# Macaron block: routed slot feed-forward, layer norms and causal attention

A Trainium2 kernel in raw Bass, and a series of changes to it. Each change is traced through the code, then its result is given.

The kernel keeps all 16 row tiles of the activations in `X` and runs a routed feed-forward step, a layer norm, eight groups of four-head causal attention and a second feed-forward step, with engines ordered only by named semaphores. In `ffn`, the vector engine normalises row tiles into `hbuf`, the tensor engine transposes them through `TR`, the scalar and vector engines split them into `XTh` and `XTl`, and `route` picks slots from the score banks. In attention, each slot (batch and head) writes four causal score tiles into the three banks of `SC`; their sign is reversed, so the vector engine takes a minimum and Exp runs with `scale=-1.0`. An identity matmul adds 1e30 above the diagonal of each tile's last 128 columns, so that Exp gives zero there. `s_sc`, `d_min` and `a_exp` each rise three times per slot and pass a score bank from the tensor engine to the vector engine, to the scalar engine and back.

## The inputs

The reference program's inputs, by name, type and shape:

~~~text
L0_attn_x: float32 [4, 512, 512]
L0_attn_Wq: float32 [512, 4096]
L0_attn_Wk: float32 [512, 1024]
L0_attn_Wv: float32 [512, 1024]
L0_attn_Wo: float32 [4096, 512]
L0_attn_bo: float32 [512]
L0_ffn_Wq: float32 [64, 512]
L0_ffn_Wr: float32 [48, 64]
L0_ffn_aux_keys: float32 [128, 64]
L0_ffn_aux_values: float32 [128, 512]
L0_ffn_Wvd: float32 [32, 512]
L0_ffn_Wvu: float32 [512, 32]
L0_ffn_Wu1: float32 [128, 512]
L0_ffn_bu1: float32 [128]
L0_ffn_Wu2: float32 [1, 128]
L0_ffn_bu2: float32 [1]
L0_ffn_gate_w1: float32 []
L0_ffn_gate_bias: float32 []
L0_ffn_log_rel: float32 [128]
~~~

## The kernel

This version passes the check below. Parts that the changes do not touch are left out, as marked.

~~~python
from contextlib import ExitStack
import concourse.bass as bass
from concourse import mybir
ALU = mybir.AluOpType
ACT = mybir.ActivationFunctionType
F32 = mybir.dt.float32
BF16 = mybir.dt.bfloat16
F16 = mybir.dt.float16
AX_X = mybir.AxisListType.X
P = 128
B, T, C = 4, 512, 512
NT = B * T // P
TB = T // P
CC = C // P
G, HG, D = 8, 4, 128
SCALE = float(D) ** -0.5
BOT, RDIM, NSLOT, VB = 64, 48, 128, 32
EPS = 1e-5
TAU_LOW, TAU_HIGH, EARLY_EXIT = 0.5, 2.0, 0.05
PSCALE = 1024.0
MASKED = 1e30
SELECTED = -3e38
SOFF = [896, 1024, 512, 0]
SBANKS = [[3], [2, 0], [1]]
TOFF = [0, 512, 896, 1152]
NP_ = 1280
PIECES = ["K", "Q0", "Q1", "V", "Q2", "Q3"]
NPC = len(PIECES)
def macaron_kernel(nc: bass.Bass, x, wqkv, wo, bo, cosq, sinq, cosk, sink,
# ... lines 30 to 32 left out
    with ctx:
        def sb(name, shape, dt):
            return ctx.enter_context(nc.sbuf_tensor(name, shape, dt))
        def pb(name, shape, dt):
            return ctx.enter_context(nc.psum_tensor(name, shape, dt))
        def sem(name):
            return ctx.enter_context(nc.semaphore(name))
        X = sb("X", [P, NT, C], F32)
# ... lines 41 to 50 left out
        kTh, kTl = sb("kTh", [P, 2, T], BF16), sb("kTl", [P, 2, T], F16)
        vh, vl = sb("vh", [P, 2, TB, D], BF16), sb("vl", [P, 2, TB, D], F16)
        qTh, qTl = sb("qTh", [P, HG, T], BF16), sb("qTl", [P, HG, T], F16)
        t1, t2 = sb("t1", [P, NROPE, T], F32), sb("t2", [P, NROPE, T], F32)
        p = sb("p", [P, 2, NP_], F32)
        pTh, pTl = sb("pTh", [P, NP_], F16), sb("pTl", [P, NP_], F16)
        oTh, oTl = sb("oTh", [P, 2, HG, T], BF16), sb("oTl", [P, 2, HG, T], F16)
        mn, rs, ri = sb("mn", [P, 2, TB], F32), sb("rs", [P, 2, TB], F32), sb("ri", [P, 2, TB], F32)
        ident = sb("ident", [P, P], F32)
        identb = sb("identb", [P, P], BF16)
        maskb = sb("maskb", [P, P], BF16)
        ones = sb("ones", [P, P], F32)
        bob = sb("bob", [P, C], F32)
        st = sb("st", [P, NT, 6], F32)
        mv = sb("mv", [P, NT, 2], F32)
        ve, sd, rstd, nw = (sb(n, [P, NT], F32) for n in ("ve", "sd", "rstd", "nw"))
        hbuf = sb("hbuf", [P, 4, C], F32)
        fwq = sb("fwq", [BOT, C], F32)
        fwr, fwrT = sb("fwr", [RDIM, BOT], F32), sb("fwrT", [BOT, RDIM], F32)
        fkeyT = sb("fkeyT", [BOT, NSLOT], F32)
        fvalT, fwvdT = sb("fvalT", [P, CC, NSLOT], F32), sb("fwvdT", [P, CC, VB], F32)
        fwvuT = sb("fwvuT", [VB, C], F32)
        fwu1T = sb("fwu1T", [P, CC, P], F32)
        bu1, wu2T = sb("bu1", [P, 1], F32), sb("wu2T", [P, 1], F32)
        bu2, gw, gb = sb("bu2", [P, 1], F32), sb("gw", [P, 1], F32), sb("gb", [P, 1], F32)
        lrb = sb("lrb", [P, NSLOT], F32)
        rk = sb("rk", [RDIM, NSLOT], F32)
        rmat = sb("rmat", [BOT, NSLOT], F32)
        u1T = sb("u1T", [VB, NSLOT], F32)
        ah, al = sb("ah", [P, CC, 2 * NSLOT], BF16), sb("al", [P, CC, 2 * NSLOT], F16)
        v2h, v2l = sb("v2h", [P, C], BF16), sb("v2l", [P, C], F16)
        uh, ul = sb("uh", [P, CC, P], BF16), sb("ul", [P, CC, P], F16)
        gT = t2
        lv, lsum = sb("lv", [P, NT], F32), sb("lsum", [P, 1], F32)
        gt, gt2, gt3, gate = (sb(n, [P, NT], F32) for n in ("gt", "gt2", "gt3", "gate"))
        rsc = t1[:, 0, :].rearrange("p (t n) -> p t n", t=TB)
        mr = t1[:, 1:3, :].rearrange("p m (t n) -> p m t n", t=TB)
        asc = p[:, :, :].rearrange("p m n -> p (m n)")[:, 0:B * T].rearrange("p (t n) -> p t n", t=NT)
        m8 = sb("m8", [P, TB, 8], F32)
        mnr, sm, gs = sb("mnr", [P, NT], F32), sb("sm", [P, NT], F32), sb("gs", [P, NT], F32)
        xa, xb = sb("xa", [P, NT], F32), sb("xb", [P, NT], F32)
        eTh = pTh[:, 0:2 * T].rearrange("p (m t) -> p m t", m=2)
        eTl = pTl[:, 0:2 * T].rearrange("p (m t) -> p m t", m=2)
        PJ = pb("PJ", [P, 2, T], F32)
        SC = pb("SC", [P, 3, T], F32)
        TR = pb("TR", [P, 2, T], F32)
        PV = pb("PV", [P, T], F32)
        SCf = SC[:, :, :].rearrange("p b n -> p (b n)")
        ld_x = [sem(f"ld_x{i}") for i in range(4)]
        ld_f = sem("ld_f")
        ld_t = sem("ld_t")
# ... lines 102 to 134 left out
        o_add = sem("o_add")
        def turn_bank(i):
            return (TR if i < 2 else PJ)[:, i % 2, :]
        def score_bank(c, j):
            return SC[:, j, :] if c % 2 == 0 else (PJ[:, 1, :], SC[:, 2, :])[j]
        x_v = x.rearrange("(n p) c -> p n c", p=P)
# ... lines 141 to 149 left out
        PROLOGUE = [("K", 0, 0, 0), ("V", 0, 0, 1), ("Q", 0, 0, 1), ("Q", 0, 1, 0)]
        EPILOGUE = [("O", G * B - 1, i, (i + 1) % 2) for i in range(TB)]
        ALL = list(PROLOGUE)
# ... lines 153 to 161 left out
        def rope_index(kind, n, idx, n0):
            if kind == "K":
                return 0 if n0 == 0 else 5 * n - 1
            return 5 * n + (1, 2, 3, 5 if n0 < G * B - 1 else 4)[idx]
# ... lines 166 to 171 left out
        def rep(g, first, last):
            return 0 if first else (G - 1 if last else 3)
# ... lines 174 to 180 left out
        def _(sp):
            fl = [(fwq[:, :], f_wq), (fwr[:, :], f_wr), (fwrT[:, :], f_wrT), (fkeyT[:, :], f_keyT),
                  (fvalT[:, :, :], f_valT.rearrange("(c p) n -> p c n", p=P)),
                  (fwvdT[:, :, :], f_wvdT.rearrange("(c p) n -> p c n", p=P)),
                  (fwvuT[:, :], f_wvuT), (fwu1T[:, :, :], f_wu1T.rearrange("(c p) n -> p c n", p=P)),
                  (bu1[:, :], f_bu1), (wu2T[:, :], f_wu2T),
                  (bu2[:, :], f_bu2.to_broadcast([P, 1])), (gw[:, :], f_gw.to_broadcast([P, 1])),
                  (gb[:, :], f_gb.to_broadcast([P, 1])), (lrb[:, :], f_lr.to_broadcast([P, NSLOT]))]
            assert len(fl) == NFL
            for dst, src in fl:
                sp.dma_start(dst, src).then_inc(ld_f, 16)
            for dst, src in ((bob[:, :], bo.to_broadcast([P, C])), (cq[:, :], cosq), (sq[:, :], sinq),
                             (ck[:, :], cosk), (sk[:, :], sink)):
                sp.dma_start(dst, src).then_inc(ld_t, 16)
            sp.dma_start(wraw[:, :, :, :], wqkv[0]).then_inc(ld_w, 16)
            sp.dma_start(woraw[:, :, :], wo[0]).then_inc(ld_wo, 16)
            def body(g, first, last):
                if not last:
                    sp.wait_ge(w_lo, NPC * g + NPC)
                    sp.dma_start(wraw[:, :, :, :], wqkv[g + 1]).then_inc(ld_w, 16)
                    sp.wait_ge(wo_lo, HG * g + HG)
                    sp.dma_start(woraw[:, :, :], wo[g + 1]).then_inc(ld_wo, 16)
            bodies(sp, body)
            for i in range(4):
                sp.wait_ge(r_xd, NT // 2 + 2 * i + 2)
                sp.wait_ge(r_xp, NT // 2 + 2 * i + 2)
                sp.dma_start(out_v[:, 4 * i:4 * i + 4, :], X[:, 4 * i:4 * i + 4, :]).then_inc(st_out, 16)
            sp.wait_ge(st_out, 64)
        @block.gpsimd
        def _(pool):
            nc.gpsimd.memset(ident[:, :], 0.0)
            nc.gpsimd.memset(identb[:, :], 0.0)
            nc.gpsimd.memset(maskb[:, :], 0.0)
            nc.gpsimd.memset(ones[:, :], 1.0).then_inc(cst0, 1)
            pool.wait_ge(cst0, 1)
            for m in (ident, identb):
                nc.gpsimd.affine_select(out=m[:, :], in_=m[:, :], compare_op=ALU.not_equal, fill=1.0,
                                        base=0, pattern=[[-1, P]], channel_multiplier=1)
            nc.gpsimd.affine_select(out=maskb[:, :], in_=maskb[:, :], compare_op=ALU.is_ge, fill=MASKED,
                                    base=0, pattern=[[-1, P]], channel_multiplier=1).then_inc(cst, 1)
            def ffn(f):
                for c in range(4):
                    pool.wait_ge(r_pen, 4 * f + c + 1)
                    a4 = asc[:, 4 * c:4 * c + 4, :]
                    nc.gpsimd.tensor_tensor(a4, a4, mr[:, c % 2, :, :], ALU.add).then_inc(r_am, 1)
                for n in range(1, NT, 2):
                    pool.wait_ge(r_xa, 8 * f + n // 2 + 1)
                    nc.gpsimd.tensor_tensor(X[:, n, :], X[:, n, :], hbuf[:, n // 2 % 2, :],
                                            ALU.add).then_inc(r_xp, 1)
            ffn(0)
            pool.wait_ge(ld_t, 80)
            for n in range(NT):
                pool.wait_ge(ln_h, NT + n + 1)
                nc.gpsimd.tensor_tensor(X[:, n, :], X[:, n, :], bob[:, :], ALU.add).then_inc(bo_add, 1)
            def w_low(g, k):
                pool.wait_ge(w_hi, NPC * g + k + 1)
                nc.gpsimd.tensor_tensor(wl[:, k, :, :], wraw[:, k, :, :], wh[:, k, :, :],
                                        ALU.subtract).then_inc(w_lo, 1)
            def rope(kind, n, idx, n0, par):
                r = rope_index(kind, n, idx, n0)
                j = rope_index(kind, n0, idx, n0) % NROPE
                pool.wait_ge(rope_mul, r + 1)
                nc.gpsimd.tensor_tensor(t1[:, j, :], t1[:, j, :], t2[:, j, :], ALU.add).then_inc(rope_sum, 1)
                pool.wait_ge(rope_hi, r + 1)
                hi, lo = (qTh[:, idx, :], qTl[:, idx, :]) if kind == "Q" else (kTh[:, par, :], kTl[:, par, :])
                nc.gpsimd.tensor_tensor(lo, t1[:, j, :], hi, ALU.subtract).then_inc(rope_lo, 1)
            for k in range(NPC):
                w_low(0, k)
# ... lines 249 to 251 left out
            def body(g, first, last):
                g0 = rep(g, first, last)
                for b in range(B):
                    for h in range(HG):
                        n, n0 = B * g + b, B * g0 + b
                        if b == 1 and h == 0:
                            for k in range(HG):
                                pool.wait_ge(wo_hi, HG * g + k + 1)
                                nc.gpsimd.tensor_tensor(wol[:, k, :], woraw[:, k, :], woh[:, k, :],
                                                        ALU.subtract).then_inc(wo_lo, 1)
                        qs, rest = tasks_of(n0, h)
                        for kind, m0, idx, _ in qs + rest:
                            if kind in "QK":
                                rope(kind, n + (m0 - n0), idx, m0, m0 % 2)
                        if not last:
                            for k in SPLIT_AT.get((b, h), []):
                                w_low(g + 1, k)
# ... lines 269 to 271 left out
        def _(act):
            for i in range(4):
                act.dma_start(X[:, 4 * i:4 * i + 4, :], x_v[:, 4 * i:4 * i + 4, :]).then_inc(ld_x[i], 16)
            act.wait_ge(ld_f, 16 * NFL)
            nc.scalar.copy(uh[:, :, :], fwu1T[:, :, :]).then_inc(fs_hi, 1)
            for c in range(CC):
                act.wait_ge(fs_pe, 5 + c)
                nc.scalar.copy(ah[:, c, :], PJ[:, c % 2, 0:2 * NSLOT]).then_inc(fs_hi, 1)
            act.wait_ge(fs_pe, 9)
            nc.scalar.copy(v2h[:, :], PV[:, :]).then_inc(fs_hi, 1)
            def roots(k):
                act.wait_ge(ln_v, k + 1)
                nc.scalar.activation(sd[:, :], ve[:, :], ACT.Sqrt).then_inc(ln_sd, 1)
            def layernorm(k):
                roots(k)
                with act.Fori(0, NT // 4) as m:
                    for i in range(4):
                        act.wait_ge(ln_t, NT * k + 4 * m + i + 1)
                        nc.scalar.copy(XTh[:, :, bass.ds(m * 4 * P + i * P, P)],
                                       turn_bank(i).rearrange("p (c t) -> p c t", c=CC)).then_inc(ln_hi, 1)
            def ffn(f):
                k = 2 * f
                def gelu(c):
                    act.wait_ge(u_ps, 4 * f + c + 1)
                    if 4 * f + c >= 2:
                        act.wait_ge(u_l, 4 * f + c - 1)
                    nc.scalar.activation(gT[:, c % 2, :], PJ[:, 0, :], ACT.Gelu_apprx_tanh,
                                         bias=bu1[:, 0:1]).then_inc(u_g, 1)
                roots(k)
                for c in range(4):
                    for n in range(4 * c, 4 * c + 4):
                        act.wait_ge(ln_t, NT * k + n + 1)
                        nc.scalar.copy(XTh[:, :, n * P:(n + 1) * P],
                                       TR[:, n % 2, :].rearrange("p (c t) -> p c t", c=CC)).then_inc(ln_hi, 1)
                        if n == 0:
                            act.wait_ge(x_ab, f + 1)
                        nc.scalar.activation(X[:, n, :], X[:, n, :], ACT.Identity, bias=xb[:, n:n + 1],
                                             scale=xa[:, n:n + 1]).then_inc(x_up, 1)
                    if c:
                        gelu(c - 1)
                gelu(3)
                act.wait_ge(g_lv, 2 * f + 1)
                nc.scalar.activation(lv[:, :], gt[:, :], ACT.Ln, bias=1.0).then_inc(g_lv, 1)
                def exps(c):
                    act.wait_ge(r_mn, 4 * f + c + 1)
                    for n in range(4 * c, 4 * c + 4):
                        ins = nc.scalar.activation(asc[:, n, :], asc[:, n, :], ACT.Exp, bias=mnr[:, n:n + 1],
                                                   scale=-1.0, accum_out=sm[:, n:n + 1])
                    ins.then_inc(r_e, 1)
                exps(0)
                exps(1)
                for j in range(2):
                    act.wait_ge(g_ex, 2 * f + j + 1)
                    nc.scalar.activation(gt2[:, :], gt[:, :], ACT.Exp, scale=-1.0).then_inc(g_exd, 1)
                def turned(c):
                    act.wait_ge(r_t, 4 * f + c + 1)
                    nc.scalar.copy(eTh[:, c % 2, :], TR[:, c % 2, :]).then_inc(r_hi, 1)
                turned(0)
                for c in range(4):
                    if c < 2:
                        exps(c + 2)
                    if c < 3:
                        turned(c + 1)
                    for n in (4 * c + 1, 4 * c + 3):
                        act.wait_ge(r_aux, NT * f + n + 1)
                        act.wait_ge(r_gs, 4 * f + c + 1)
                        if n >= 5:
                            act.wait_ge(r_xp, 8 * f + n // 2 - 1)
                        nc.scalar.activation(hbuf[:, n // 2 % 2, :], PJ[:, 0, :], ACT.Copy,
                                             scale=gs[:, n:n + 1]).then_inc(r_xa, 1)
            ffn(0)
            layernorm(1)
# ... lines 344 to 354 left out
            def value_hi(n, n0, bank):
                act.wait_ge(s_v, n + 1)
                nc.scalar.copy(vh[:, n0 % 2, :, :],
                               PJ[:, bank, :].rearrange("p (a d) -> p a d", a=TB)).then_inc(v_hi, 1)
            def p_hi(s, j):
                act.wait_ge(s_tr, 4 * s + j + 1)
                w = (TB - j) * P
                nc.scalar.copy(pTh[:, TOFF[j]:TOFF[j] + w], TR[:, j % 2, 0:w]).then_inc(tr_hi, 1)
            def out_hi(s, b, h):
                act.wait_ge(s_pv, s + 1)
                nc.scalar.mul(oTh[:, b % 2, h, :], PV[:, :], 1.0 / PSCALE).then_inc(o_hi, 1)
# ... lines 366 to 372 left out
            def body(g, first, last):
                g0 = rep(g, first, last)
                for b in range(B):
                    for h in range(HG):
                        n, n0 = B * g + b, B * g0 + b
                        s = 4 * n + h
                        prev = not (first and b == 0 and h == 0)
                        pb_, ph_ = ((b - 1) % B if h == 0 else b), (h - 1) % HG
                        if prev:
                            p_hi(s - 1, 0)
                            p_hi(s - 1, 1)
                        for k, tiles in enumerate(SBANKS):
                            act.wait_ge(d_min, 3 * s + k + 1)
                            for i in tiles:
                                w = (i + 1) * P
                                ins = nc.scalar.activation(
                                    p[:, h % 2, SOFF[i]:SOFF[i] + w], SCf[:, SOFF[i]:SOFF[i] + w], ACT.Exp,
                                    bias=mn[:, h % 2, i:i + 1], scale=-1.0, accum_out=rs[:, h % 2, i:i + 1])
                            ins.then_inc(a_exp, 1)
                        if prev:
                            p_hi(s - 1, 2)
                            p_hi(s - 1, 3)
                            qs, rest = tasks_of(n0 if h else n0 - 1, ph_)
                            for kind, m0, idx, _ in qs + rest:
                                if kind in "QK":
                                    rope(kind, n + (m0 - n0), idx, m0, m0 % 2)
                        if b == 1 and h == 0:
                            act.wait_ge(ld_wo, 16 * g + 16)
                            if not first:
                                act.wait_ge(s_o, 16 * g)
                            for k in range(HG):
                                nc.scalar.copy(woh[:, k, :], woraw[:, k, :]).then_inc(wo_hi, 1)
                        if prev:
                            out_hi(s - 1, pb_, ph_)
                        for kind, m0, idx, bank in tasks_of(n0, h)[1]:
                            if kind == "V":
                                value_hi(n + (m0 - n0), m0, bank)
                        if not last:
                            for k in SPLIT_AT.get((b, h), []):
                                pc = PIECES[k]
                                reader = {"K": (s_k, 4 * g + 4), "V": (s_v, 4 * g + 4)}.get(
                                    pc, (s_q, 16 * g + 12 + int(pc[1:] or 0) + 1 if pc[0] == "Q" else 0))
                                w_high(g + 1, k, reader)
            bodies(act, body)
            SL = G * B * HG
# ... lines 418 to 422 left out
        def _(dve):
            chain = [0]
            def link(ins):
                chain[0] += 1
                ins.then_inc(dch, 1)
                dve.wait_ge(dch, chain[0])
            def moments(n):
                return nc.vector.bn_stats(st[:, n, :], X[:, n, :]).then_inc(ln_m, 1)
            for n in range(NT):
                if n % 4 == 0:
                    dve.wait_ge(ld_x[n // 4], 16)
                moments(n)
            dve.wait_ge(fs_pe, 1)
            nc.vector.tensor_copy(rk[:, :], PV[0:RDIM, 0:NSLOT]).then_inc(fs_ev, 1)
            dve.wait_ge(fs_pe, 2)
            nc.vector.tensor_copy(rmat[:, :], TR[0:BOT, 0, 0:NSLOT]).then_inc(fs_ev, 1)
            dve.wait_ge(fs_pe, 4)
            nc.vector.tensor_copy(u1T[:, :], SC[0:VB, 0, 0:NSLOT]).then_inc(fs_ev, 1)
            dve.wait_ge(fs_hi, 1)
            nc.vector.tensor_tensor(ul[:, :, :], fwu1T[:, :, :], uh[:, :, :], ALU.subtract).then_inc(fs_lo, 1)
            for c in range(CC):
                dve.wait_ge(fs_hi, c + 2)
                nc.vector.tensor_tensor(al[:, c, :], PJ[:, c % 2, 0:2 * NSLOT], ah[:, c, :],
                                        ALU.subtract).then_inc(fs_lo, 1)
            dve.wait_ge(fs_hi, 6)
            nc.vector.tensor_tensor(v2l[:, :], PV[:, :], v2h[:, :], ALU.subtract).then_inc(fs_lo, 1)
            def statistics(k):
                dve.wait_ge(ln_m, NT * (k + 1))
                for n in range(NT):
                    ins = nc.vector.bn_aggr(mv[:, n, :], st[:, n, :])
                link(ins)
                nc.vector.tensor_scalar_add(ve[:, :], mv[:, :, 1], EPS).then_inc(ln_v, 1)
                dve.wait_ge(ln_sd, k + 1)
                link(nc.vector.reciprocal(rstd[:, :], sd[:, :]))
                link(nc.vector.tensor_tensor(nw[:, :], rstd[:, :], rstd[:, :], ALU.mult))
                link(nc.vector.tensor_tensor(nw[:, :], nw[:, :], ve[:, :], ALU.mult))
                link(nc.vector.tensor_scalar(nw[:, :], nw[:, :], -0.5, 1.5, ALU.mult, ALU.add))
                link(nc.vector.tensor_tensor(rstd[:, :], rstd[:, :], nw[:, :], ALU.mult))
            def layernorm(k):
                statistics(k)
                def normal(n, i):
                    xt = X[:, bass.ds(n, 1), :].rearrange("p a c -> p (a c)")
                    nc.vector.tensor_scalar(hbuf[:, i, :], xt, mv[:, bass.ds(n, 1), 0], rstd[:, bass.ds(n, 1)],
                                            ALU.subtract, ALU.mult).then_inc(ln_h, 1)
                def low(m, i):
                    dve.wait_ge(ln_hi, NT * k + 4 * m + i + 1)
                    cols = bass.ds(m * 4 * P + i * P, P)
                    nc.vector.tensor_tensor(XTl[:, :, cols], turn_bank(i).rearrange("p (c t) -> p c t", c=CC),
                                            XTh[:, :, cols], ALU.subtract).then_inc(ln_lo, 1)
                for n in range(3):
                    normal(n, n)
                with dve.Fori(0, NT // 4 - 1) as m:
                    for i in range(4):
                        normal(m * 4 + i + 3, (i + 3) % 4)
                        low(m, i)
                normal(NT - 1, 3)
                for i in range(4):
                    low(NT // 4 - 1, i)
            def ffn(f):
                k = 2 * f
                statistics(k)
                nc.vector.tensor_scalar(xa[:, :], rstd[:, :], 0.5, 1.0, ALU.mult, ALU.add)
                nc.vector.scalar_tensor_tensor(out=xb[:, :], in0=mv[:, :, 0], scalar=-0.5, in1=rstd[:, :],
                                               op0=ALU.mult, op1=ALU.mult).then_inc(x_ab, 1)
                def normal(n):
                    nc.vector.tensor_scalar(hbuf[:, n % 2, :], X[:, n, :], mv[:, n, 0:1], rstd[:, n:n + 1],
                                            ALU.subtract, ALU.mult).then_inc(ln_h, 1)
                def route(c, step):
                    a4 = asc[:, 4 * c:4 * c + 4, :]
                    if step < 2:
                        bank = score_bank(c, step).rearrange("p (t n) -> p t n", t=2)
                        lr2 = lrb[:, :].unsqueeze(1).to_broadcast([P, 2, NSLOT])
                        ts = slice(2 * step, 2 * step + 2)
                        dve.wait_ge(r_sc, 8 * f + 2 * c + step + 1)
                        nc.vector.scalar_tensor_tensor(out=rsc[:, ts, :], in0=bank[:, :, 0:NSLOT],
                                                       scalar=RDIM ** -0.5, in1=lr2, op0=ALU.mult, op1=ALU.add)
                        nc.vector.scalar_tensor_tensor(out=a4[:, ts, :], in0=bank[:, :, NSLOT:2 * NSLOT],
                                                       scalar=-BOT ** -0.5, in1=lr2, op0=ALU.mult,
                                                       op1=ALU.subtract).then_inc(r_use, 1)
                    if step == 2:
                        dve.wait_ge(r_use, 8 * f + 2 * c + 2)
                        for i in range(TB):
                            ins = nc.vector.max(m8[:, i, :], rsc[:, i, :])
                        link(ins)
                    if step == 3:
                        if c >= 2:
                            dve.wait_ge(r_am, 4 * f + c - 1)
                        for i in range(TB):
                            ins = nc.vector.match_replace(mr[:, c % 2, i, :], m8[:, i, :], rsc[:, i, :], SELECTED)
                        link(ins)
                        nc.vector.tensor_scalar(mr[:, c % 2, :, :], mr[:, c % 2, :, :], 0.99 * SELECTED, MASKED,
                                                ALU.is_gt, ALU.mult).then_inc(r_pen, 1)
                def minima(c):
                    dve.wait_ge(r_am, 4 * f + c + 1)
                    nc.vector.tensor_reduce(mnr[:, 4 * c:4 * c + 4], asc[:, 4 * c:4 * c + 4, :], AX_X,
                                            ALU.min).then_inc(r_mn, 1)
                normal(0)
                for c in range(6):
                    for i in range(4):
                        n = 4 * c + i
                        if n < NT - 1:
                            normal(n + 1)
                        if c >= 2:
                            route(c - 2, i)
                        if n < NT:
                            dve.wait_ge(ln_hi, NT * k + n + 1)
                            nc.vector.tensor_tensor(XTl[:, :, n * P:(n + 1) * P],
                                                    TR[:, n % 2, :].rearrange("p (c t) -> p c t", c=CC),
                                                    XTh[:, :, n * P:(n + 1) * P], ALU.subtract).then_inc(ln_lo, 1)
                    if c == 0:
                        link(nc.vector.reciprocal(gt2[:, :], ve[:, :]))
                        nc.vector.tensor_tensor(gt[:, :], mv[:, :, 1], gt2[:, :], ALU.mult).then_inc(g_lv, 1)
                    if c >= 3:
                        minima(c - 3)
                dve.wait_ge(g_lv, 2 * f + 2)
                nc.vector.reduce_sum(lsum[:, :], lv[:, :], AX_X).then_inc(g_sum, 1)
                minima(3)
                dve.wait_ge(g_ps, f + 1)
                link(nc.vector.tensor_scalar(lsum[:, :], PV[:, NT:NT + 1], 1.0 / (B * T), 1e-6, ALU.mult, ALU.add))
                link(nc.vector.reciprocal(lsum[:, :], lsum[:, :]))
                link(nc.vector.tensor_scalar(gt3[:, :], lv[:, :], lsum[:, 0:1], 0.5, ALU.mult, ALU.mult))
                def sigmoid_from(j):
                    nc.vector.tensor_scalar_max(gt[:, :], gt[:, :], -80.0).then_inc(g_ex, 1)
                    dve.wait_ge(g_exd, 2 * f + j + 1)
                    link(nc.vector.tensor_scalar_add(gt2[:, :], gt2[:, :], 1.0))
                    link(nc.vector.reciprocal(gt2[:, :], gt2[:, :]))
                link(nc.vector.tensor_scalar(gt[:, :], PV[:, 0:NT], bu2[:, 0:1], None, ALU.add))
# ... lines 550 to 560 left out
                dve.wait_ge(x_up, NT * (f + 1))
                def low(c):
                    c4 = slice(4 * c, 4 * c + 4)
                    dve.wait_ge(r_e, 4 * f + c + 1)
                    link(nc.vector.reciprocal(sm[:, c4], sm[:, c4]))
                    nc.vector.tensor_tensor(gs[:, c4], sm[:, c4], gate[:, c4], ALU.mult).then_inc(r_gs, 1)
                    dve.wait_ge(r_hi, 4 * f + c + 1)
                    nc.vector.tensor_tensor(eTl[:, c % 2, :], TR[:, c % 2, :], eTh[:, c % 2, :],
                                            ALU.subtract).then_inc(r_lo, 1)
                def next_moments(c):
                    if f == 0:
# ... lines 572 to 576 left out
                for c in range(4):
# ... lines 578 to 581 left out
                    for n in (4 * c, 4 * c + 2):
                        dve.wait_ge(r_aux, NT * f + n + 1)
                        nc.vector.scalar_tensor_tensor(out=X[:, n, :], in0=SC[:, 2, :], scalar=gs[:, n:n + 1],
                                                       in1=X[:, n, :], op0=ALU.mult, op1=ALU.add).then_inc(r_xd, 1)
                    if c:
                        next_moments(c - 1)
# ... lines 588 to 594 left out
            def rope(kind, n, idx, n0, bank):
# ... lines 596 to 604 left out
                H = P // 2
                nc.vector.tensor_tensor(t1[:, j, :], PJ[:, bank, :], c_[:, :], ALU.mult)
                nc.vector.tensor_tensor(t2[0:H, j, :], PJ[H:P, bank, :], s_[0:H, :], ALU.mult)
                nc.vector.tensor_tensor(t2[H:P, j, :], PJ[0:H, bank, :], s_[H:P, :], ALU.mult).then_inc(rope_mul, 1)
            def value_lo(n, n0, bank):
                dve.wait_ge(v_hi, n + 1)
                nc.vector.tensor_tensor(vl[:, n0 % 2, :, :], PJ[:, bank, :].rearrange("p (a d) -> p a d", a=TB),
                                        vh[:, n0 % 2, :, :], ALU.subtract).then_inc(v_lo, 1)
            def project_add(n, i, b, bank):
                dve.wait_ge(s_o, 4 * n + i + 1)
                xt = X[:, TB * b + i, :]
                nc.vector.tensor_tensor(xt, PJ[:, bank, :], xt, ALU.add).then_inc(o_add, 1)
            def p_lo(s, j):
                dve.wait_ge(tr_hi, 4 * s + j + 1)
                w = (TB - j) * P
                nc.vector.tensor_tensor(pTl[:, TOFF[j]:TOFF[j] + w], TR[:, j % 2, 0:w], pTh[:, TOFF[j]:TOFF[j] + w],
                                        ALU.subtract).then_inc(tr_lo, 1)
            def out_lo(s, b, h):
                dve.wait_ge(o_hi, s + 1)
                nc.vector.scalar_tensor_tensor(out=oTl[:, b % 2, h, :], in0=PV[:, :], scalar=1.0 / PSCALE,
                                               in1=oTh[:, b % 2, h, :], op0=ALU.mult,
                                               op1=ALU.subtract).then_inc(o_lo, 1)
            for kind, n, idx, bank in PROLOGUE:
                if kind in "QK":
# ... lines 629 to 632 left out
            def body(g, first, last):
                g0 = rep(g, first, last)
                for b in range(B):
                    for h in range(HG):
                        n, n0 = B * g + b, B * g0 + b
                        s = 4 * n + h
                        prev = not (first and b == 0 and h == 0)
                        pb_, ph_ = ((b - 1) % B if h == 0 else b), (h - 1) % HG
                        if prev:
                            p_lo(s - 1, 0)
                            p_lo(s - 1, 1)
                        for k, tiles in enumerate(SBANKS):
                            dve.wait_ge(s_sc, 3 * s + k + 1)
                            for i in tiles:
                                w = (i + 1) * P
                                ins = nc.vector.tensor_reduce(mn[:, h % 2, i:i + 1], SCf[:, SOFF[i]:SOFF[i] + w],
                                                              AX_X, ALU.min)
                            ins.then_inc(d_min, 1)
                        if prev:
                            p_lo(s - 1, 2)
                            p_lo(s - 1, 3)
                        dve.wait_ge(a_exp, 3 * s + 3)
                        nc.vector.reciprocal(ri[:, h % 2, :], rs[:, h % 2, :]).then_inc(d_rec, 1)
                        dve.wait_ge(d_rec, s + 1)
                        for i in range(TB - 1, -1, -1):
                            pt = p[:, h % 2, SOFF[i]:SOFF[i] + (i + 1) * P]
                            ins = nc.vector.tensor_scalar(pt, pt, ri[:, h % 2, i:i + 1], PSCALE, ALU.mult, ALU.mult)
                        ins.then_inc(d_norm, 1)
                        qs, rest = tasks_of(n0, h)
# ... lines 662 to 677 left out
            SL = G * B * HG
# ... lines 679 to 688 left out
        def _(pe):
# ... lines 690 to 694 left out
            pe.wait_ge(ld_f, 16 * NFL)
            mm(PV[0:RDIM, 0:NSLOT], fwrT[:, :], fkeyT[:, :], start=True, stop=True).then_inc(fs_pe, 1)
            pe.wait_ge(fs_ev, 1)
            mm(TR[0:BOT, 0, 0:NSLOT], fwr[:, :], rk[:, :], start=True, stop=True).then_inc(fs_pe, 1)
            for c in range(CC):
                ins = mm(SC[0:VB, 0, 0:NSLOT], fwvdT[:, c, :], fvalT[:, c, :], start=c == 0, stop=c == CC - 1)
            ins.then_inc(fs_pe, 2)
            pe.wait_ge(fs_ev, 2)
            for c in range(CC):
# ... lines 704 to 706 left out
                mm(PJ[:, c % 2, NSLOT:2 * NSLOT], fwq[:, c * P:(c + 1) * P], fkeyT[:, :],
                   start=True, stop=True).then_inc(fs_pe, 1)
            pe.wait_ge(fs_ev, 3)
            mm(PV[:, :], u1T[:, :], fwvuT[:, :], start=True, stop=True).then_inc(fs_pe, 1)
            pe.wait_ge(cst, 1)
            def layernorm(k):
                with pe.Fori(0, NT // 4) as m:
                    for i in range(4):
                        pe.wait_ge(ln_h, NT * k + 4 * m + i + 1)
                        pe.wait_ge(ln_lo, NT * k + 4 * m + i - 3)
                        for c in range(CC):
                            ins = nc.tensor.transpose(turn_bank(i)[:, c * P:(c + 1) * P],
                                                      hbuf[:, i, c * P:(c + 1) * P], ident[:, :])
                        ins.then_inc(ln_t, 1)
            def ffn(f):
# ... lines 722 to 738 left out
                def score(c, i):
                    if c >= 2 and i == 0:
                        pe.wait_ge(r_use, 8 * f + 2 * (c - 2) + 2)
                    n = 4 * c + i
                    bank = score_bank(c, i // 2)[:, (i % 2) * 2 * NSLOT:(i % 2 + 1) * 2 * NSLOT]
# ... lines 744 to 747 left out
                    if i % 2:
                        ins.then_inc(r_sc, 1)
                for c in range(5):
                    for i in range(4):
                        n = 4 * c + i
                        if c < 4:
                            pe.wait_ge(ln_h, NT * k + n + 1)
                            if n >= 2:
                                pe.wait_ge(ln_lo, NT * k + n - 1)
                            for j in range(CC):
                                ins = nc.tensor.transpose(TR[:, n % 2, j * P:(j + 1) * P],
                                                          hbuf[:, n % 2, j * P:(j + 1) * P], ident[:, :])
                            ins.then_inc(ln_t, 1)
                        if c and i == 0:
                            if c == 1:
                                pe.wait_ge(fs_lo, 6)
                            pe.wait_ge(ln_lo, NT * k + 4 * c)
                        if c:
                            score(c - 1, i)
# ... lines 767 to 770 left out
                pe.wait_ge(g_sum, f + 1)
                mm(PV[:, NT:NT + 1], ones[:, :], lsum[:, :], start=True, stop=True).then_inc(g_ps, 1)
                def turn(c):
                    pe.wait_ge(r_e, 4 * f + c + 1)
# ... lines 775 to 778 left out
                for c in range(4):
# ... lines 780 to 782 left out
                    for i in range(TB):
# ... lines 784 to 787 left out
                        mm3(PJ[:, 0, :] if n % 2 else SC[:, 2, :], eTh[:, c % 2, ts], eTl[:, c % 2, ts],
                            v2h[:, :], v2l[:, :], True, True).then_inc(r_aux, 1)
            ffn(0)
            layernorm(1)
# ... lines 792 to 802 left out
            def project(kind, n, idx, n0, bank, g):
                b, k = proj(kind, n, idx, n0, bank)
                xs = slice(b * T, (b + 1) * T)
                out_ = PJ[:, bank, :]
                if kind in "QK":
                    pe.wait_ge(w_lo, NPC * g + k + 1)
                    for c in range(CC):
                        ins = mm3(out_, wh[:, k, c, :], wl[:, k, c, :], XTh[:, c, xs], XTl[:, c, xs],
                                  c == 0, c == CC - 1)
                    ins.then_inc(s_q if kind == "Q" else s_k, 1)
                elif kind == "V":
                    pe.wait_ge(w_lo, NPC * g + k + 1)
                    for t in range(TB):
                        ts = slice(b * T + t * P, b * T + (t + 1) * P)
                        for c in range(CC):
                            ins = mm3(out_[:, t * D:(t + 1) * D], XTh[:, c, ts], XTl[:, c, ts],
                                      wh[:, k, c, :], wl[:, k, c, :], c == 0, c == CC - 1)
                    ins.then_inc(s_v, 1)
                else:
                    if idx == 0:
                        pe.wait_ge(o_lo, 4 * n + 4)
                        pe.wait_ge(wo_lo, HG * g + HG)
                    ts = slice(idx * P, (idx + 1) * P)
                    for h in range(HG):
                        ins = mm3(out_, oTh[:, b % 2, h, ts], oTl[:, b % 2, h, ts], woh[:, h, :], wol[:, h, :],
                                  h == 0, h == HG - 1)
                    ins.then_inc(s_o, 1)
            def transposed(s, s0, j):
# ... lines 831 to 834 left out
                else:
                    pe.wait_ge(ln_lo, 2 * NT)
                for i in range(j, TB):
                    ins = nc.tensor.transpose(TR[:, j % 2, (i - j) * P:(i - j + 1) * P],
# ... lines 839 to 851 left out
            def scores(s, s0, n, n0, h):
                pe.wait_ge(rope_lo, rope_index("Q", n, h, n0) + 1)
                for k, tiles in enumerate(SBANKS):
                    if s0 > 0:
                        pe.wait_ge(a_exp, 3 * s + k - 2)
                    for i in tiles:
                        w = (i + 1) * P
                        ts = slice(i * P, w)
                        o = SCf[:, SOFF[i]:SOFF[i] + w]
                        qh, ql, kh, kl = (qTh[:, h, ts], qTl[:, h, ts], kTh[:, n0 % 2, 0:w], kTl[:, n0 % 2, 0:w])
                        mm(o, qh, kh, start=True, stop=False)
                        mm(o, qh, kl, start=False, stop=False)
                        mm(o, ql, kh, start=False, stop=False)
                        ins = mm(SCf[:, SOFF[i] + w - P:SOFF[i] + w], identb[:, :], maskb[:, :],
                                 start=False, stop=True)
                    ins.then_inc(s_sc, 1)
            pe.wait_ge(ln_lo, 2 * NT)
            for kind, n, idx, bank in PROLOGUE:
                if kind == "V":
                    pass
                project(kind, n, idx, n, bank, 0)
            pe.wait_ge(v_lo, 1)
            def body(g, first, last):
                g0 = rep(g, first, last)
                for b in range(B):
                    for h in range(HG):
                        n, n0 = B * g + b, B * g0 + b
                        s, s0 = 4 * n + h, 4 * n0 + h
                        prev = s0 > 0
                        def run(tasks):
                            for kind, m0, idx, bank in tasks:
                                project(kind, n + (m0 - n0), idx, m0, bank, g + (m0 // B - g0))
                        if prev:
                            transposed(s - 1, s0 - 1, 0)
                            transposed(s - 1, s0 - 1, 1)
                        scores(s, s0, n, n0, h)
                        if prev:
                            if h == 1:
                                pe.wait_ge(v_lo, n + 1)
                            attend(s - 1, s0 - 1, 0)
                            transposed(s - 1, s0 - 1, 2)
                            attend(s - 1, s0 - 1, 1)
                            transposed(s - 1, s0 - 1, 3)
                        qs, rest = tasks_of(n0, h)
                        run(qs)
                        if prev:
                            attend(s - 1, s0 - 1, 2)
                            attend(s - 1, s0 - 1, 3)
                        run(rest)
            bodies(pe, body)
            SL = G * B * HG
# ... lines 903 to 913 left out
NROPE = 4
NFL = 14
SPLIT_AT = {(2, 1): [0], (2, 3): [1], (3, 0): [2, 3], (3, 1): [4], (3, 2): [5]}
def kernel(**inputs):
# ... lines 918 to 944 left out
    args = [nc.dram_tensor(f"in_{k}", v.shape, mybir.dt.from_np(v.dtype), kind="ExternalInput").ap()
            for k, v in arrays.items()]
    out = nc.dram_tensor("out_0", (B * T, C), F32, kind="ExternalOutput").ap()
# ... lines 948 to 951 left out
~~~

## The check

Each version is built for the chip and then run in the instruction-level simulator with its race detector on. The run must end, and the outputs must be finite and agree with the reference within bounds. A version can fail by a data race (a PSUM bank conflict among them), a semaphore race, a deadlock, NaN or inf, wrong values, a read of memory that it has not written, or a refusal by the build. The simulator fills memory that was never written with NaN and refuses most reads of bytes that still belong to an earlier tile.

## Change 1, to the kernel above

This one passes the check and is taken as given; a later change starts from it.

~~~diff
--- before.py
+++ after.py
@@ -867,8 +867,6 @@
                     ins.then_inc(s_sc, 1)
             pe.wait_ge(ln_lo, 2 * NT)
             for kind, n, idx, bank in PROLOGUE:
-                if kind == "V":
-                    pass
                 project(kind, n, idx, n, bank, 0)
             pe.wait_ge(v_lo, 1)
             def body(g, first, last):
~~~

## Change 2, on top of change 1

~~~diff
--- before.py
+++ after.py
@@ -57,8 +57,7 @@
         oTh, oTl = sb("oTh", [P, 2, HG, T], BF16), sb("oTl", [P, 2, HG, T], F16)
         mn, rs, ri = sb("mn", [P, 2, TB], F32), sb("rs", [P, 2, TB], F32), sb("ri", [P, 2, TB], F32)
         ident = sb("ident", [P, P], F32)
-        identb = sb("identb", [P, P], BF16)
-        maskb = sb("maskb", [P, P], BF16)
+        mask = sb("mask", [P, T], BF16)
         ones = sb("ones", [P, P], F32)
         bob = sb("bob", [P, C], F32)
         st = sb("st", [P, NT, 6], F32)
@@ -74,9 +73,7 @@
         bu1, wu2T = sb("bu1", [P, 1], F32), sb("wu2T", [P, 1], F32)
         bu2, gw, gb = sb("bu2", [P, 1], F32), sb("gw", [P, 1], F32), sb("gb", [P, 1], F32)
         lrb = sb("lrb", [P, NSLOT], F32)
-        rk = sb("rk", [RDIM, NSLOT], F32)
-        rmat = sb("rmat", [BOT, NSLOT], F32)
-        u1T = sb("u1T", [VB, NSLOT], F32)
+        rk, rmat, u1T = hbuf[0:RDIM, 2, 0:NSLOT], hbuf[0:BOT, 2, NSLOT:2 * NSLOT], hbuf[0:VB, 2, 2 * NSLOT:3 * NSLOT]
         ah, al = sb("ah", [P, CC, 2 * NSLOT], BF16), sb("al", [P, CC, 2 * NSLOT], F16)
         v2h, v2l = sb("v2h", [P, C], BF16), sb("v2l", [P, C], F16)
         uh, ul = sb("uh", [P, CC, P], BF16), sb("ul", [P, CC, P], F16)
@@ -87,6 +84,7 @@
         mr = t1[:, 1:3, :].rearrange("p m (t n) -> p m t n", t=TB)
         asc = p[:, :, :].rearrange("p m n -> p (m n)")[:, 0:B * T].rearrange("p (t n) -> p t n", t=NT)
         m8 = sb("m8", [P, TB, 8], F32)
+        took = sb("took", [P, 3], F32)
         mnr, sm, gs = sb("mnr", [P, NT], F32), sb("sm", [P, NT], F32), sb("gs", [P, NT], F32)
         xa, xb = sb("xa", [P, NT], F32), sb("xb", [P, NT], F32)
         eTh = pTh[:, 0:2 * T].rearrange("p (m t) -> p m t", m=2)
@@ -209,14 +207,12 @@
         @block.gpsimd
         def _(pool):
             nc.gpsimd.memset(ident[:, :], 0.0)
-            nc.gpsimd.memset(identb[:, :], 0.0)
-            nc.gpsimd.memset(maskb[:, :], 0.0)
+            nc.gpsimd.memset(mask[:, :], 0.0)
             nc.gpsimd.memset(ones[:, :], 1.0).then_inc(cst0, 1)
             pool.wait_ge(cst0, 1)
-            for m in (ident, identb):
-                nc.gpsimd.affine_select(out=m[:, :], in_=m[:, :], compare_op=ALU.not_equal, fill=1.0,
-                                        base=0, pattern=[[-1, P]], channel_multiplier=1)
-            nc.gpsimd.affine_select(out=maskb[:, :], in_=maskb[:, :], compare_op=ALU.is_ge, fill=MASKED,
+            nc.gpsimd.affine_select(out=ident[:, :], in_=ident[:, :], compare_op=ALU.not_equal, fill=1.0,
+                                    base=0, pattern=[[-1, P]], channel_multiplier=1)
+            nc.gpsimd.affine_select(out=mask[:, T - P:T], in_=mask[:, T - P:T], compare_op=ALU.is_ge, fill=MASKED,
                                     base=0, pattern=[[-1, P]], channel_multiplier=1).then_inc(cst, 1)
             def ffn(f):
                 for c in range(4):
@@ -643,10 +639,13 @@
                             p_lo(s - 1, 1)
                         for k, tiles in enumerate(SBANKS):
                             dve.wait_ge(s_sc, 3 * s + k + 1)
+                            nc.vector.memset(took[0:1, k:k + 1], 0.0)
                             for i in tiles:
                                 w = (i + 1) * P
-                                ins = nc.vector.tensor_reduce(mn[:, h % 2, i:i + 1], SCf[:, SOFF[i]:SOFF[i] + w],
-                                                              AX_X, ALU.min)
+                                sc = SCf[:, SOFF[i]:SOFF[i] + w]
+                                ins = nc.vector.tensor_tensor_reduce(
+                                    out=sc, in0=sc, in1=mask[:, T - w:T], scale=1.0, scalar=3e38,
+                                    op0=ALU.add, op1=ALU.min, accum_out=mn[:, h % 2, i:i + 1])
                             ins.then_inc(d_min, 1)
                         if prev:
                             p_lo(s - 1, 2)
@@ -861,9 +860,7 @@
                         qh, ql, kh, kl = (qTh[:, h, ts], qTl[:, h, ts], kTh[:, n0 % 2, 0:w], kTl[:, n0 % 2, 0:w])
                         mm(o, qh, kh, start=True, stop=False)
                         mm(o, qh, kl, start=False, stop=False)
-                        mm(o, ql, kh, start=False, stop=False)
-                        ins = mm(SCf[:, SOFF[i] + w - P:SOFF[i] + w], identb[:, :], maskb[:, :],
-                                 start=False, stop=True)
+                        ins = mm(o, ql, kh, start=False, stop=True)
                     ins.then_inc(s_sc, 1)
             pe.wait_ge(ln_lo, 2 * NT)
             for kind, n, idx, bank in PROLOGUE:
~~~

The change moves the causal mask from an identity matmul to an in-place `tensor_tensor_reduce` on `SCf`, adds a memset of `took`, and places `rk`, `rmat` and `u1T` inside `hbuf`. Two things are to be checked: whether each masked write to `SCf` is ordered after its matmuls and before the Exp that reads it, and whether plane 2 of `hbuf` stays unwritten by others until those three are read.

Each bank group of a slot ends with `ins = mm(o, ql, kh, start=False, stop=True)` and `ins.then_inc(s_sc, 1)`. The Trainium skill's TensorE page says matmuls complete in program order, so the count `3 * s + k + 1` covers every product of the group. The reduce then adds `mask[:, T - w:T]`, whose 1e30 entries lie in its last 128 columns, the tile's diagonal block. `d_min` rises on the group's last reduce and the Exp waits for it. `mask` is complete, because the tensor engine passed `pe.wait_ge(cst, 1)` before any score. `took` gets column `k` only; the previous slot's write there is ordered through `d_min`, `a_exp` and `s_sc`.

`rk`, `rmat` and `u1T` take columns 0-127, 128-255 and 256-383 of plane 2. The printed `ffn` code uses planes 0 and 1; after the three setup copies plane 2 is next written by `layernorm`. Before any of that, the vector engine passes `dve.wait_ge(fs_hi, 6)`. The sixth `fs_hi` follows `fs_pe` 9, raised by the matmul that reads `u1T`, the last of the setup, so the three have been read.

Verdict: it passes the check.

Result: the version passed the check.

## Change 3, on top of change 2

~~~diff
--- before.py
+++ after.py
@@ -639,13 +639,10 @@
                             p_lo(s - 1, 1)
                         for k, tiles in enumerate(SBANKS):
                             dve.wait_ge(s_sc, 3 * s + k + 1)
-                            nc.vector.memset(took[0:1, k:k + 1], 0.0)
                             for i in tiles:
                                 w = (i + 1) * P
-                                sc = SCf[:, SOFF[i]:SOFF[i] + w]
-                                ins = nc.vector.tensor_tensor_reduce(
-                                    out=sc, in0=sc, in1=mask[:, T - w:T], scale=1.0, scalar=3e38,
-                                    op0=ALU.add, op1=ALU.min, accum_out=mn[:, h % 2, i:i + 1])
+                                ins = nc.vector.tensor_reduce(mn[:, h % 2, i:i + 1], SCf[:, SOFF[i]:SOFF[i] + w],
+                                                              AX_X, ALU.min)
                             ins.then_inc(d_min, 1)
                         if prev:
                             p_lo(s - 1, 2)
~~~

The change replaces the memset of `took` and the in-place `tensor_tensor_reduce` with a `tensor_reduce` that takes the minimum straight from `SCf`. Two things are to be checked: whether the diagonal block of each score tile carries the causal mask when Exp reads `SCf`, and whether `mn` holds the minimum over the allowed keys of each row when `d_min` is raised.

In the version it starts from, the tensor engine's last product per tile is `ins = mm(o, ql, kh, start=False, stop=True)`, so `SCf` leaves it unmasked. `mask[:, T - w:T]` entered only as `in1` of `tensor_tensor_reduce`, which wrote the sum back with `out=sc`. The new `tensor_reduce` writes `mn` alone, and outside its own setup on GpSimd `mask` has no printed reader left. Tile `i` spans `(i + 1) * P` columns, so its last 128 are keys of the row's own block. Row r of that block keeps 127 - r later keys as ordinary scores when Exp reads them.

`mn` is ready when `d_min` rises, but it is the minimum over all `w` columns, forbidden ones included. As a shift alone this would cancel, since `p` is multiplied by `ri`, the reciprocal of `rs`. The surplus terms do not cancel: `accum_out=rs[:, h % 2, i:i + 1]` sums them and `p` keeps their weights. Only the last row of each block is free of them. All semaphore counts are unchanged, so the run ends with finite outputs that attend to future keys.

Verdict: it gives wrong values.

Result: the version gave wrong values.

~~~text
output 0 (4, 512, 512): relative error 1.185e-01 (under 2e-2 is asked for); farthest at (1, 349, 42): 4.848203182220459 for -18.22880744934082
~~~

## Change 4, to the kernel above

~~~diff
--- before.py
+++ after.py
@@ -74,9 +74,7 @@
         bu1, wu2T = sb("bu1", [P, 1], F32), sb("wu2T", [P, 1], F32)
         bu2, gw, gb = sb("bu2", [P, 1], F32), sb("gw", [P, 1], F32), sb("gb", [P, 1], F32)
         lrb = sb("lrb", [P, NSLOT], F32)
-        rk = sb("rk", [RDIM, NSLOT], F32)
-        rmat = sb("rmat", [BOT, NSLOT], F32)
-        u1T = sb("u1T", [VB, NSLOT], F32)
+        rk, rmat, u1T = hbuf[0:RDIM, 2, 0:NSLOT], hbuf[0:BOT, 2, NSLOT:2 * NSLOT], hbuf[0:VB, 2, 2 * NSLOT:3 * NSLOT]
         ah, al = sb("ah", [P, CC, 2 * NSLOT], BF16), sb("al", [P, CC, 2 * NSLOT], F16)
         v2h, v2l = sb("v2h", [P, C], BF16), sb("v2l", [P, C], F16)
         uh, ul = sb("uh", [P, CC, P], BF16), sb("ul", [P, CC, P], F16)
~~~

The change drops the separate tensors `rk`, `rmat` and `u1T` and makes them slices of plane 2 of `hbuf`. Two things are to be checked: whether every matmul that reads the three slices has finished before `normal` in `layernorm` first writes plane 2 of `hbuf`, and whether the three slices occupy disjoint columns with the partitions and shapes their matmuls and copies expect.

The setup matmuls raise `fs_pe` by 1, 1, 2, four times 1, and finally 1 on `mm(PV[:, :], u1T[:, :], fwvuT[:, :], start=True, stop=True)`, which makes 9. The scalar engine waits for 9 before it copies `v2h`, its sixth `fs_hi`, and the vector engine passes `dve.wait_ge(fs_hi, 6)` before it runs `ffn` or `layernorm`. By the Trainium skill's TensorE page matmuls complete in program order, so 9 covers the earlier setup matmuls too. After the three setup copies plane 2 is next written by `normal(2, 2)` in `layernorm`; the printed writes to `hbuf` in `ffn` go to `n % 2` or `n // 2 % 2`, planes 0 and 1. The readers are therefore done.

`rk` is 48 partitions by columns 0-127, `rmat` 64 by 128-255, `u1T` 32 by 256-383, all inside the 512 columns of a plane and starting at partition 0. These are the shapes of the dropped tensors and of the copies from `PV[0:RDIM, 0:NSLOT]`, `TR[0:BOT, 0, 0:NSLOT]` and `SC[0:VB, 0, 0:NSLOT]`. The dtype stays F32, and no copy overwrites another.

Verdict: it passes the check.

Result: the version passed the check.

## Change 5, to the kernel above

~~~diff
--- before.py
+++ after.py
@@ -487,53 +487,50 @@
                 def normal(n):
                     nc.vector.tensor_scalar(hbuf[:, n % 2, :], X[:, n, :], mv[:, n, 0:1], rstd[:, n:n + 1],
                                             ALU.subtract, ALU.mult).then_inc(ln_h, 1)
-                def route(c, step):
+                def route(c):
                     a4 = asc[:, 4 * c:4 * c + 4, :]
-                    if step < 2:
-                        bank = score_bank(c, step).rearrange("p (t n) -> p t n", t=2)
+                    for j in range(2):
+                        bank = score_bank(c, j).rearrange("p (t n) -> p t n", t=2)
                         lr2 = lrb[:, :].unsqueeze(1).to_broadcast([P, 2, NSLOT])
-                        ts = slice(2 * step, 2 * step + 2)
-                        dve.wait_ge(r_sc, 8 * f + 2 * c + step + 1)
-                        nc.vector.scalar_tensor_tensor(out=rsc[:, ts, :], in0=bank[:, :, 0:NSLOT],
+                        dve.wait_ge(r_sc, 8 * f + 2 * c + j + 1)
+                        nc.vector.scalar_tensor_tensor(out=rsc[:, 2 * j:2 * j + 2, :], in0=bank[:, :, 0:NSLOT],
                                                        scalar=RDIM ** -0.5, in1=lr2, op0=ALU.mult, op1=ALU.add)
-                        nc.vector.scalar_tensor_tensor(out=a4[:, ts, :], in0=bank[:, :, NSLOT:2 * NSLOT],
-                                                       scalar=-BOT ** -0.5, in1=lr2, op0=ALU.mult,
-                                                       op1=ALU.subtract).then_inc(r_use, 1)
-                    if step == 2:
-                        dve.wait_ge(r_use, 8 * f + 2 * c + 2)
-                        for i in range(TB):
-                            ins = nc.vector.max(m8[:, i, :], rsc[:, i, :])
-                        link(ins)
-                    if step == 3:
-                        if c >= 2:
-                            dve.wait_ge(r_am, 4 * f + c - 1)
-                        for i in range(TB):
-                            ins = nc.vector.match_replace(mr[:, c % 2, i, :], m8[:, i, :], rsc[:, i, :], SELECTED)
-                        link(ins)
-                        nc.vector.tensor_scalar(mr[:, c % 2, :, :], mr[:, c % 2, :, :], 0.99 * SELECTED, MASKED,
-                                                ALU.is_gt, ALU.mult).then_inc(r_pen, 1)
+                        nc.vector.scalar_tensor_tensor(out=a4[:, 2 * j:2 * j + 2, :],
+                                                       in0=bank[:, :, NSLOT:2 * NSLOT], scalar=-BOT ** -0.5,
+                                                       in1=lr2, op0=ALU.mult, op1=ALU.subtract).then_inc(r_use, 1)
+                    dve.wait_ge(r_use, 8 * f + 2 * c + 2)
+                    for i in range(TB):
+                        ins = nc.vector.max(m8[:, i, :], rsc[:, i, :])
+                    link(ins)
+                    if c >= 2:
+                        dve.wait_ge(r_am, 4 * f + c - 1)
+                    for i in range(TB):
+                        ins = nc.vector.match_replace(mr[:, c % 2, i, :], m8[:, i, :], rsc[:, i, :], SELECTED)
+                    link(ins)
+                    nc.vector.tensor_scalar(mr[:, c % 2, :, :], mr[:, c % 2, :, :], 0.99 * SELECTED, MASKED,
+                                            ALU.is_gt, ALU.mult).then_inc(r_pen, 1)
                 def minima(c):
                     dve.wait_ge(r_am, 4 * f + c + 1)
                     nc.vector.tensor_reduce(mnr[:, 4 * c:4 * c + 4], asc[:, 4 * c:4 * c + 4, :], AX_X,
                                             ALU.min).then_inc(r_mn, 1)
                 normal(0)
-                for c in range(6):
-                    for i in range(4):
-                        n = 4 * c + i
+                for c in range(4):
+                    for n in range(4 * c, 4 * c + 4):
                         if n < NT - 1:
                             normal(n + 1)
-                        if c >= 2:
-                            route(c - 2, i)
-                        if n < NT:
-                            dve.wait_ge(ln_hi, NT * k + n + 1)
-                            nc.vector.tensor_tensor(XTl[:, :, n * P:(n + 1) * P],
-                                                    TR[:, n % 2, :].rearrange("p (c t) -> p c t", c=CC),
-                                                    XTh[:, :, n * P:(n + 1) * P], ALU.subtract).then_inc(ln_lo, 1)
+                        dve.wait_ge(ln_hi, NT * k + n + 1)
+                        nc.vector.tensor_tensor(XTl[:, :, n * P:(n + 1) * P],
+                                                TR[:, n % 2, :].rearrange("p (c t) -> p c t", c=CC),
+                                                XTh[:, :, n * P:(n + 1) * P], ALU.subtract).then_inc(ln_lo, 1)
                     if c == 0:
                         link(nc.vector.reciprocal(gt2[:, :], ve[:, :]))
                         nc.vector.tensor_tensor(gt[:, :], mv[:, :, 1], gt2[:, :], ALU.mult).then_inc(g_lv, 1)
-                    if c >= 3:
-                        minima(c - 3)
+                    if c:
+                        route(c - 1)
+                    if c >= 2:
+                        minima(c - 2)
+                route(3)
+                minima(2)
                 dve.wait_ge(g_lv, 2 * f + 2)
                 nc.vector.reduce_sum(lsum[:, :], lv[:, :], AX_X).then_inc(g_sum, 1)
                 minima(3)
~~~

The change runs all steps of `route` in one call after each chunk's `normal` and `XTl` work, instead of spreading them between row tiles, and calls `minima` one chunk earlier. Two things are to be checked: whether every wait on `r_sc`, `r_am` and `r_use` can be met in the new order of the engines' streams, and whether `rsc`, `m8` and `mr` are free before each `route` rewrites them.

`route(c)` needs `r_sc` at `8 * f + 2 * c + 2`, raised by `score(c, 3)` in the tensor engine's pass `c + 1`. For `c` below 3 that score stands behind the transpose of row tile `4 * c + 7`, whose `normal` the vector engine has issued and whose `XTl` it has finished by then; pass 4 transposes nothing. In the other direction, `score(2, 0)` and `score(3, 0)` want `r_use` at `8 * f` plus 2 and plus 4, which `route(0)` and `route(1)` give at the end of vector passes 1 and 2. GpSimd raises `r_am` number `c + 1` after `r_pen` number `c + 1`, and every `minima(c)` stands behind `route(c)`. No wait depends on a later instruction of its own stream.

Inside `route`, the wait on `r_use` at `8 * f + 2 * c + 2` closes the writes of `rsc` before `max`. The `link` after `max` completes `m8`, and the `link` after `match_replace` ends the reads of `m8` and `rsc`, so the next `route` may rewrite both. `mr` has two planes: `route(2)` and `route(3)` wait for `r_am` at `4 * f` plus 1 and plus 2, GpSimd's reads of chunks 0 and 1 from those planes.

Verdict: it passes the check.

Result: the version passed the check.

## Change 6, on top of change 5

~~~diff
--- before.py
+++ after.py
@@ -447,7 +447,11 @@
             dve.wait_ge(fs_hi, 6)
             nc.vector.tensor_tensor(v2l[:, :], PV[:, :], v2h[:, :], ALU.subtract).then_inc(fs_lo, 1)
             def statistics(k):
-                dve.wait_ge(ln_m, NT * (k + 1))
+                for n in range(NT):
+                    if k == 0 and n % 4 == 0:
+                        dve.wait_ge(ld_x[n // 4], 16)
+                    ins = nc.vector.bn_stats(st[:, n, :], X[:, n, :])
+                link(ins)
                 for n in range(NT):
                     ins = nc.vector.bn_aggr(mv[:, n, :], st[:, n, :])
                 link(ins)
@@ -465,19 +469,19 @@
                     nc.vector.tensor_scalar(hbuf[:, i, :], xt, mv[:, bass.ds(n, 1), 0], rstd[:, bass.ds(n, 1)],
                                             ALU.subtract, ALU.mult).then_inc(ln_h, 1)
                 def low(m, i):
-                    dve.wait_ge(ln_hi, NT * k + 4 * m + i + 1)
-                    cols = bass.ds(m * 4 * P + i * P, P)
-                    nc.vector.tensor_tensor(XTl[:, :, cols], turn_bank(i).rearrange("p (c t) -> p c t", c=CC),
+                    dve.wait_ge(ln_hi, NT * k + 2 * m + i + 1)
+                    cols = bass.ds(m * 2 * P + i * P, P)
+                    nc.vector.tensor_tensor(XTl[:, :, cols], TR[:, i, :].rearrange("p (c t) -> p c t", c=CC),
                                             XTh[:, :, cols], ALU.subtract).then_inc(ln_lo, 1)
-                for n in range(3):
-                    normal(n, n)
-                with dve.Fori(0, NT // 4 - 1) as m:
-                    for i in range(4):
-                        normal(m * 4 + i + 3, (i + 3) % 4)
-                        low(m, i)
-                normal(NT - 1, 3)
-                for i in range(4):
-                    low(NT // 4 - 1, i)
+                normal(0, 0)
+                with dve.Fori(0, NT // 2 - 1) as m:
+                    normal(m * 2 + 1, 1)
+                    low(m, 0)
+                    normal(m * 2 + 2, 0)
+                    low(m, 1)
+                normal(NT - 1, 1)
+                low(NT // 2 - 1, 0)
+                low(NT // 2 - 1, 1)
             def ffn(f):
                 k = 2 * f
                 statistics(k)
@@ -525,12 +529,8 @@
                     if c == 0:
                         link(nc.vector.reciprocal(gt2[:, :], ve[:, :]))
                         nc.vector.tensor_tensor(gt[:, :], mv[:, :, 1], gt2[:, :], ALU.mult).then_inc(g_lv, 1)
-                    if c:
-                        route(c - 1)
-                    if c >= 2:
-                        minima(c - 2)
-                route(3)
-                minima(2)
+                    if c >= 3:
+                        minima(c - 3)
                 dve.wait_ge(g_lv, 2 * f + 2)
                 nc.vector.reduce_sum(lsum[:, :], lv[:, :], AX_X).then_inc(g_sum, 1)
                 minima(3)
~~~

The change computes `bn_stats` inside `statistics`, rewrites the vector side of `layernorm` around two `hbuf` planes and the `TR` banks, removes the `route` calls, delays `minima(0)` and drops `minima(1)` and `minima(2)`. Two things are to be checked: whether `r_use` and `r_pen` reach every count that other engines wait for, and whether `normal` and `low` use the `hbuf` planes and banks that the tensor and scalar engines use for each row tile.

`r_use` and `r_pen` are raised only inside `route`, and its calls are gone, so both stay at 0 in `ffn(0)`. GpSimd's first wait there is `pool.wait_ge(r_pen, 4 * f + c + 1)` for 1. The tensor engine in pass 3 transposes row tile 12, bringing `ln_t` to 13, then enters `score(2, 0)`, which waits for `r_use` at 2. The transposes of tile 13 stand behind that wait. The scalar engine needs `ln_t` 14 for tile 13, so `ln_hi` stays at 13. The vector engine at `n = 13` waits for `ln_hi` 14 and can go no further, so nothing later in its stream can raise `r_use`.

In `layernorm`, the tensor engine still reads `hbuf[:, i, ...]` for `i` 0 to 3 and writes `turn_bank(i)`, which is `PJ` for 2 and 3. The new `normal` fills planes 0 and 1 only, and `low` takes its PSUM bank from `TR` only. That is a second fault, but `ffn(0)` precedes `layernorm(1)` on the tensor and scalar engines, so the run stops before it.

Verdict: it deadlocks.

Result: the version deadlocked.

~~~text
DeadlockException: Deadlock detected!
simulate(): machine quiescent with 65 timeline(s) still parked — deadlock:
  core 0 I-136: parked on SemWait { wait: SyncWait { sync_type: semaphore, id: 134, ant_name: Some("r_pen"), wait_mode: sem_ge_imm, wait_value: Some(1), wait_reg: None }, receive_overhead_ns: 35 }
  core 0 I-138: parked on DeviceAcquire { device: Engine { engine: Pool, component: WAIT_STAGE }, role: OTHER, parts: DeviceParts { mask: 65535, mode: 0 } }
  core 0 I-140: parked on DeviceAcquire { device: Engine { engine: Pool, component: WAIT_STAGE }, role: OTHER, parts: DeviceParts { mask: 65535, mode: 0 } }
  core 0 I-142: parked on DeviceAcquire { device: Engine { engine: Pool, component: WAIT_STAGE }, role: OTHER, parts: DeviceParts { mask: 65535, mode: 0 } }
[cut]
~~~
